# A change to a kernel

A Trainium2 kernel in Tile for eight cores. Each change is traced through the code before it is run; then its result is given, and at the end why.

## The inputs

From the reference program:

~~~python
kernel_name = 'mk_xattn_seq_d1_seqx_r2_59d396'
~~~

The reference program's inputs, by name, type and shape, before any split over the cores:

~~~text
x: bfloat16 [16, 100, 640]
ctx_768: bfloat16 [16, 722, 384]
L0_xattn_Wq: bfloat16 [640, 640]
L0_xattn_Wk: bfloat16 [384, 640]
L0_xattn_Wv: bfloat16 [384, 640]
L0_xattn_Wq_ca: bfloat16 [4, 640]
L0_xattn_Wk_ca: bfloat16 [384, 640]
L0_xattn_Wv_ca: bfloat16 [384, 640]
L0_xattn_Wout: bfloat16 [640, 640]
L0_xattn_b_out: bfloat16 [640]
~~~

## The kernel

This version passes the check below.

~~~python
import numpy as np
import ml_dtypes
import concourse.bass as bass
from concourse import mybir
from concourse.bass_isa import ReduceOp
from concourse.libnrt import get_dma_mask_from_physical, logical_to_physical_core_id
from concourse.libnrt import PhysicalAddress
F32 = mybir.dt.float32
BF16 = mybir.dt.bfloat16
ACT = mybir.ActivationFunctionType
ALU = mybir.AluOpType
AX = mybir.AxisListType
ENG = mybir.EngineType
B = 2
S = 100
H = 640
C = 384
NH = 8
D = 80
NK = 718
NT = 4
KT = 6
KOFF = [0, 128, 256, 384, 512, 590]
SCALE = float(D) ** -0.5
PIECES = []
for _j in range(5):
    for _h in range(NH):
        lo, hi = max(128 * _j, D * _h), min(128 * _j + 128, D * _h + D)
        if lo < hi:
            PIECES.append((_j, _h))
NP = len(PIECES)
def input_shard_spec():
    chip = ("core_a", "core_b", "hbm")
    return {"x": (chip, None, None), "ctx_768": (chip, None, None)}
def _masks():
    p = np.arange(128)
    mq = np.zeros((128, NP), np.float32)
    for i, (j, h) in enumerate(PIECES):
        mq[(128 * j + p) // D == h, i] = SCALE
    mh = np.zeros((128, 5, NH), np.float32)
    for j in range(5):
        for h in range(NH):
            mh[(128 * j + p) // D == h, j, h] = 1.0
    b, r, h, t = p // 64, (p // 32) % 2, (p // 4) % 8, p % 4
    mr = np.zeros((128, B, NH), np.float32)
    mv = np.zeros((128, NH), np.float32)
    for hh in range(NH):
        for bb in range(B):
            mr[(b == bb) & (r == 0) & (h == hh), bb, hh] = SCALE
        mv[h == hh, hh] = 1.0
    tail = (p >= 50).astype(np.float32).reshape(128, 1)
    return np.concatenate(
        [mq, mh.reshape(128, -1), mr.reshape(128, -1), mv, tail], axis=1
    ).astype(np.float32)
def _sel():
    idx = np.linspace(0, C - 1, S).astype(np.int64)
    s = np.zeros((C, S), np.float32)
    s[idx, np.arange(S)] = 1.0
    return s.reshape(3, 128, S).transpose(1, 0, 2).reshape(128, 3 * S)
def kernel(tc, ins, outs):
    nc = tc.nc
    x, ctx = ins["x"], ins["ctx_768"]
    out = outs[0]
    cst16 = np.concatenate([np.eye(128, dtype=np.float32), _sel()], axis=1)
    cst16_d = nc.inline_tensor(cst16.astype(ml_dtypes.bfloat16), name="cst16")
    cst32_d = nc.inline_tensor(_masks(), name="cst32")
    NM = NP + 40 + 16 + 8 + 1
    with (
        tc.tile_pool(name="w", bufs=1) as wp,
        tc.tile_pool(name="wk", bufs=2) as kp,
        tc.psum_pool(name="ps", bufs=2) as pp,
    ):
        def persist(shape, dtype, name):
            return wp.tile(shape, dtype, name=name)
        ctxn = [persist([128, KT, C], BF16, f"ctxn{b}") for b in range(B)]
        cst = persist([128, 128 + 3 * S], BF16, "cst")
        msk = persist([128, NM], F32, "msk")
        wk = persist([128, 3, H], BF16, "wk")
        wv = persist([128, 3, H], BF16, "wv")
        wq = persist([128, 5, H], BF16, "wq")
        wo = persist([128, 5, H], BF16, "wo")
        wkca = persist([128, 3, H], BF16, "wkca")
        wvca = persist([128, 3, H], BF16, "wvca")
        wqca = persist([128, H], BF16, "wqca")
        xna = persist([S, B, H], BF16, "xna")
        xn = [xna[:, b, :] for b in range(B)]
        carep = persist([128, C], BF16, "carep")
        xa = [persist([S, NH, D + 1], BF16, f"xa{b}") for b in range(B)]
        bias = persist([S, H], BF16, "bias")
        ident = cst[:, 0:128]
        def sel(c):
            return cst[:, 128 + c * S : 128 + (c + 1) * S]
        o = 0
        mq = msk[:, o : o + NP]
        o += NP
        mh = msk[:, o : o + 40].rearrange("p (j h) -> p j h", j=5)
        o += 40
        mr = msk[:, o : o + 16].rearrange("p (b h) -> p b h", b=B)
        o += 16
        mv = msk[:, o : o + 8]
        o += 8
        mtail = msk[:, o : o + 1]
        def load_ctx(b, eng):
            eng.dma_start(
                out=ctxn[b][:, 0:5, :],
                in_=ctx[b, 0:640, :].rearrange("(t p) c -> p t c", p=128),
            )
            eng.dma_start(out=ctxn[b][0:82, 5, :], in_=ctx[b, 640:722, :])
        def load_w(t, name, eng):
            eng.dma_start(out=t[:], in_=ins[name][:, :].rearrange("(k p) n -> p k n", p=128))
        junk = persist([128, 512], BF16, "junk")
        nc.vector.memset(junk[:], 0.0)
        nc.vector.memset(wqca[:], 0.0)
        nc.scalar.dma_start(out=cst[:, 0:128], in_=cst16_d[:, 0:128])
        load_ctx(0, nc.sync)
        load_w(wk, "L0_xattn_Wk", nc.sync)
        nc.scalar.dma_start(out=xna[:], in_=x[:, :, :].rearrange("b s h -> s b h"))
        nc.scalar.dma_start(out=msk[:], in_=cst32_d[:, :])
        load_w(wq, "L0_xattn_Wq", nc.sync)
        for b in range(B):
            nc.scalar.dma_start(
                out=carep[b * 64 : b * 64 + 64, :],
                in_=ctx[b, NK : NK + NT, :].unsqueeze(0).to_broadcast([16, NT, C]),
            )
        nc.scalar.dma_start(out=wqca[0:NT, :], in_=ins["L0_xattn_Wq_ca"][:, :])
        nc.sync.dma_start(
            out=bias[:], in_=ins["L0_xattn_b_out"][:].unsqueeze(0).to_broadcast([S, H])
        )
        nc.sync.dma_start(out=cst[:, 128:], in_=cst16_d[:, 128:])
        load_w(wv, "L0_xattn_Wv", nc.sync)
        load_ctx(1, nc.sync)
        load_w(wkca, "L0_xattn_Wk_ca", nc.sync)
        load_w(wvca, "L0_xattn_Wv_ca", nc.sync)
        load_w(wo, "L0_xattn_Wout", nc.sync)
        ctxT = [persist([128, 3, NK + NT], BF16, f"ctxT{b}") for b in range(B)]
        kT = [persist([128, 5, NK], BF16, f"kT{b}") for b in range(B)]
        vv = [persist([128, KT, NH, D + 1], BF16, f"vv{b}") for b in range(B)]
        xT = persist([128, 5, B * S], BF16, "xT")
        qm = persist([128, NP, B, S], BF16, "qm")
        pT = [
            [persist([128, KT, 128], BF16, f"pT{b}_{h}") for h in range(NH)]
            for b in range(B)
        ]
        p1T = [persist([S, NH, 128], BF16, f"p1T{b}") for b in range(B)]
        xb = [persist([S, H], F32, f"xb{b}") for b in range(B)]
        p2c = [persist([S, 128], BF16, f"p2c{b}") for b in range(B)]
        p2T = [persist([128, S], BF16, f"p2T{b}") for b in range(B)]
        recv = [persist([S, 7, H], BF16, f"recv{b}") for b in range(B)]
        res = [persist([S, H], BF16, f"res{b}") for b in range(B)]
        for b in range(B):
            for h in range(NH):
                nc.vector.memset(pT[b][h][:, :, S:128], 0.0)
            nc.gpsimd.memset(p1T[b][:, :, S:128], 0.0)
            nc.gpsimd.memset(p2c[b][:], 0.0)
            nc.gpsimd.memset(vv[b][:, 0:5, :, D : D + 1], 1.0)
            nc.gpsimd.memset(xa[b][:, :, D : D + 1], 1.0)
        nc.gpsimd.memset(recv[0][:].rearrange("p b c -> p (b c)").bitcast(F32), 0.0)
        nc.vector.memset(recv[1][:].rearrange("p b c -> p (b c)").bitcast(F32), 0.0)
        for b in range(B):
            nc.gpsimd.tensor_copy(
                vv[b][:, 5, :, D : D + 1], mtail.unsqueeze(1).to_broadcast([128, NH, 1])
            )
            nc.gpsimd.tensor_copy(
                xa[b][:, :, 0:D], xn[b].rearrange("p (h d) -> p h d", h=NH)
            )
        def g_tile(dtype=F32):
            return pp.tile(
                [128, 512 if dtype == F32 else 1024], dtype, name="g", tag="g", bufs=4
            )
        def s_tile():
            return pp.tile([128, 2, 512], F32, name="s", tag="s", bufs=2)
        def copy(eng, o_, i_):
            if eng is nc.scalar:
                nc.scalar.copy(o_, i_)
            else:
                nc.vector.tensor_copy(o_, i_)
        mm = nc.tensor.matmul
        def st_ctxT(b, c, eng):
            ps = g_tile(BF16)
            for t in range(KT):
                n = 128 if t < 5 else 82
                nc.tensor.transpose(
                    ps[:, t * 128 : t * 128 + n],
                    ctxn[b][0:n, t, c * 128 : c * 128 + 128],
                    ident[0:n, 0:n],
                )
            copy(eng, ctxT[b][:, c, :], ps[:, 0 : NK + NT])
        def st_k(b, j, *engs):
            for half in range(2):
                ps = g_tile()
                for c in range(3):
                    mm(
                        ps[:, 0:359],
                        wk[:, c, j * 128 : j * 128 + 128],
                        ctxT[b][:, c, half * 359 : half * 359 + 359],
                        start=(c == 0),
                        stop=(c == 2),
                    )
                copy(engs[half], kT[b][:, j, half * 359 : half * 359 + 359], ps[:, 0:359])
        def st_v(b, t, *engs):
            for half in range(2):
                ps = g_tile()
                eng = engs[half]
                for c in range(3):
                    mm(
                        ps[:, 0:320],
                        ctxT[b][:, c, KOFF[t] : KOFF[t] + 128],
                        wv[:, c, half * 320 : half * 320 + 320],
                        start=(c == 0),
                        stop=(c == 2),
                    )
                o_ = vv[b][:, t, half * 4 : half * 4 + 4, 0:D]
                i_ = ps[:, 0:320].rearrange("p (h d) -> p h d", h=4)
                if t < 5:
                    copy(eng, o_, i_)
                elif eng is nc.scalar:
                    nc.scalar.activation(o_, i_, ACT.Copy, scale=mtail)
                else:
                    nc.vector.tensor_scalar(o_, i_, mtail, None, ALU.mult)
        def st_xT():
            ps = g_tile(BF16)
            for b in range(B):
                for k in range(5):
                    nc.tensor.transpose(
                        ps[:, k * 200 + b * S : k * 200 + b * S + S],
                        xn[b][:, k * 128 : k * 128 + 128],
                        ident[0:S, 0:S],
                    )
            copy(nc.vector, xT[:].rearrange("p k n -> p (k n)"), ps[:, 0:1000])
        def st_q(j):
            ps = g_tile()
            for k in range(5):
                mm(
                    ps[:, 0:200],
                    wq[:, k, j * 128 : j * 128 + 128],
                    xT[:, k, :],
                    start=(k == 0),
                    stop=(k == 4),
                )
            idx = [i for i, (jj, _) in enumerate(PIECES) if jj == j]
            p0, n = idx[0], len(idx)
            nc.vector.tensor_tensor(
                qm[:, p0 : p0 + n, :, :].rearrange("p n b q -> p n (b q)"),
                ps[:, 0:200].unsqueeze(1).to_broadcast([128, n, 200]),
                mq[:, p0 : p0 + n].unsqueeze(2).to_broadcast([128, n, 200]),
                ALU.mult,
            )
        pend = {}
        def st_s(b, h):
            ps = s_tile()
            pcs = [(i, j) for i, (j, hh) in enumerate(PIECES) if hh == h]
            for t in range(KT):
                for n, (i, j) in enumerate(pcs):
                    mm(
                        ps[:, t // 3, (t % 3) * S : (t % 3) * S + S],
                        kT[b][:, j, KOFF[t] : KOFF[t] + 128],
                        qm[:, i, b, :],
                        start=(n == 0),
                        stop=(n == len(pcs) - 1),
                    )
            mx = kp.tile([128, S], F32, name="mx", bufs=3)
            nc.vector.tensor_reduce(
                mx[:],
                ps[:, :, 0:300].rearrange("p a (t q) -> p q a t", t=3),
                AX.XY,
                ALU.max,
            )
            gx = kp.tile([128, S], F32, name="gx", bufs=3)
            nc.gpsimd.partition_all_reduce(gx[:], mx[:], 128, ReduceOp.max)
            pend[(b, h)] = (ps, gx)
        def st_e(b, h):
            ps, gx = pend.pop((b, h))
            sd = kp.tile([128, KT, S], F32, name="sd", bufs=3)
            nc.vector.tensor_tensor(
                sd[:].rearrange("p (a t) q -> p a t q", a=2),
                ps[:, :, 0:300].rearrange("p a (t q) -> p a t q", t=3),
                gx[:].unsqueeze(1).unsqueeze(1).to_broadcast([128, 2, 3, S]),
                ALU.subtract,
            )
            pend[(b, h)] = sd
        def st_x(b, h):
            sd = pend.pop((b, h))
            nc.scalar.activation(pT[b][h][:, :, 0:S], sd[:], ACT.Exp)
        hs = [None] * B
        hsT = [None] * B
        def st_pv(b, heads):
            ps = g_tile()
            if heads[0] == 0:
                hs[b] = kp.tile([S, H], BF16, name="hs")
            for i, h in enumerate(heads):
                for t in range(KT):
                    mm(
                        ps[:, i * 81 : i * 81 + 81],
                        pT[b][h][:, t, :],
                        vv[b][:, t, h, :],
                        start=(t == 0),
                        stop=(t == KT - 1),
                    )
            norm(ps, hs[b][:, heads[0] * D : (heads[-1] + 1) * D], len(heads))
        def norm(ps, dst, n):
            o4 = ps[0:S, 0 : n * 81].rearrange("p (h d) -> p h d", h=n)
            ri = kp.tile([S, n, 1], F32, name=f"ri{n}")
            nc.vector.reciprocal(ri[:], o4[:, :, D : D + 1])
            nc.vector.tensor_tensor(
                dst.rearrange("p (h d) -> p h d", h=n),
                o4[:, :, 0:D],
                ri[:].to_broadcast([S, n, D]),
                ALU.mult,
            )
        def st_hsT(b, js, eng):
            ps = g_tile()
            if js[0] == 0:
                hsT[b] = kp.tile([128, 5, S], BF16, name="hsT")
            n = len(js)
            for i, j in enumerate(js):
                mm(
                    ps[:, i * S : i * S + S],
                    hs[b][:, j * 128 : j * 128 + 128],
                    ident[0:S, 0:S],
                    start=True,
                    stop=False,
                )
                mm(
                    ps[:, i * S : i * S + S],
                    v2bd[:, j * 128 : j * 128 + 128],
                    p2T[b][:],
                    start=False,
                    stop=True,
                )
            copy(
                eng,
                hsT[b][:, js[0] : js[0] + n, :].rearrange("p j q -> p (j q)"),
                ps[:, 0 : n * S],
            )
        wps = {}
        def st_wo(b, half, js):
            if js[0] == 0:
                wps[(b, half)] = g_tile()
            ps2 = wps[(b, half)]
            hf = slice(half * 320, half * 320 + 320)
            for j in js:
                mm(
                    ps2[0:S, 0:320],
                    hsT[b][:, j, :],
                    wo[:, j, hf],
                    start=(j == 0),
                    stop=(j == 4),
                )
            if js[-1] == 4:
                nc.vector.tensor_tensor(
                    res[b][:, hf], ps2[0:S, 0:320], xb[b][:, hf], ALU.add
                )
        caT = persist([128, 3, 128], BF16, "caT")
        wbd = persist([128, 5, 4, NH, NT], BF16, "wbd")
        caG = [persist([128, NH, S], BF16, f"caG{b}") for b in range(B)]
        zf = persist([128, B * S], F32, "zf")
        zz_l = persist([128, S], BF16, "zz_l")
        p1 = [None] * B
        hh1 = [None] * B
        k2bd = [persist([128, 5, NH, NT], BF16, f"k2bd{b}") for b in range(B)]
        v2bd = persist([128, H], BF16, "v2bd")
        hs1T = persist([128, 5, B * S], BF16, "hs1T")
        q2T = persist([128, 5, B * S], BF16, "q2T")
        def ca_T():
            psx = g_tile(BF16)
            for c in range(3):
                nc.tensor.transpose(
                    psx[:, c * 128 : c * 128 + 128], carep[:, c * 128 : c * 128 + 128], ident
                )
            copy(nc.scalar, caT[:].rearrange("p c n -> p (c n)"), psx[:, 0:384])
        def ca_w():
            ps = g_tile()
            for j in range(5):
                mm(
                    ps[:, j * NT : j * NT + NT],
                    wqca[:, j * 128 : j * 128 + 128],
                    ident[:, 0:NT],
                    start=True,
                    stop=True,
                )
            for r in range(4):
                nc.vector.tensor_tensor(
                    wbd[:, :, r, :, :],
                    ps[:, 0:20].rearrange("p (j t) -> p j t", j=5).unsqueeze(2).to_broadcast([128, 5, NH, NT]),
                    mh.unsqueeze(3).to_broadcast([128, 5, NH, NT]),
                    ALU.mult,
                )
        def ca_g():
            ps = g_tile()
            for c in range(3):
                mm(ps[:, 0:S], caT[:, c, :], sel(c), start=(c == 0), stop=(c == 2))
            copy(nc.scalar, zz_l[:], ps[:, 0:S])
        def ca_z():
            ps = g_tile()
            for j in range(5):
                mm(
                    ps[:, 0:200],
                    wbd[:, j, :, :, :].rearrange("p r h t -> p (r h t)"),
                    xT[:, j, :],
                    start=(j == 0),
                    stop=(j == 4),
                )
            copy(nc.scalar, zf[:], ps[:, 0:200])
        def ca_m(b):
            nc.vector.tensor_tensor(
                caG[b][:],
                zf[:, b * S : b * S + S].unsqueeze(1).to_broadcast([128, NH, S]),
                mr[:, b, :].unsqueeze(2).to_broadcast([128, NH, S]),
                ALU.mult,
            )
        def st_xb(b):
            nc.vector.tensor_tensor(xb[b][:], xn[b], bias[:], ALU.add)
        def warm(n):
            ps = g_tile()
            for _ in range(n):
                mm(ps[:], junk[:, 0:128], junk[:], start=True, stop=True)
        def ca_kv():
            ps = g_tile()
            for j in range(5):
                for c in range(3):
                    mm(
                        ps[:, j * 8 : j * 8 + 8],
                        wkca[:, c, j * 128 : j * 128 + 128],
                        caT[:, c, :].rearrange("p (b g t) -> p b g t", b=B, g=16)[:, :, 0, :],
                        start=(c == 0),
                        stop=(c == 2),
                    )
            for b in range(B):
                nc.vector.tensor_tensor(
                    k2bd[b][:],
                    ps[:, 0:40].rearrange("p (j b t) -> p j b t", j=5, b=B)[:, :, b, :].unsqueeze(2).to_broadcast([128, 5, NH, NT]),
                    mh.unsqueeze(3).to_broadcast([128, 5, NH, NT]),
                    ALU.mult,
                )
        def ca_v():
            for half in range(2):
                ps = g_tile()
                for c in range(3):
                    mm(
                        ps[:, 0:320],
                        caT[:, c, :],
                        wvca[:, c, half * 320 : half * 320 + 320],
                        start=(c == 0),
                        stop=(c == 2),
                    )
                nc.vector.tensor_tensor(
                    v2bd[:, half * 320 : half * 320 + 320].rearrange("p (h d) -> p h d", h=4),
                    ps[:, 0:320].rearrange("p (h d) -> p h d", h=4),
                    mv[:, half * 4 : half * 4 + 4].unsqueeze(2).to_broadcast([128, 4, D]),
                    ALU.mult,
                )
        def ca_s1(b, half):
            if half == 0:
                p1[b] = kp.tile([S, NH, S], BF16, name="p1")
            if True:
                ps = g_tile()
                mm(
                    ps[0:S, 0:400],
                    zz_l[:],
                    caG[b][:, half * 4 : half * 4 + 4, :].rearrange("p h q -> p (h q)"),
                    start=True,
                    stop=True,
                )
                v = ps[0:S, 0:400].rearrange("p (h k) -> p h k", h=4)
                m1 = kp.tile([S, 4], F32, name="m1")
                nc.vector.tensor_reduce(m1[:], v, AX.X, ALU.max, negate=True)
                for hh in range(4):
                    nc.scalar.activation(
                        p1[b][:, half * 4 + hh, :],
                        v[:, hh, :],
                        ACT.Exp,
                        bias=m1[:, hh : hh + 1],
                    )
        def ca_p1T(b):
            ps = g_tile(BF16)
            for h in range(NH):
                nc.tensor.transpose(ps[0:S, h * S : h * S + S], p1[b][:, h, :], ident[0:S, 0:S])
            copy(
                nc.scalar,
                p1T[b][:, :, 0:S],
                ps[0:S, 0:800].rearrange("p (h q) -> p h q", h=NH),
            )
        def ca_hs1(b):
            hh1[b] = kp.tile([S, H], BF16, name="h1")
            for half in range(2):
                ps = g_tile()
                for hh in range(4):
                    h = half * 4 + hh
                    mm(
                        ps[:, hh * 81 : hh * 81 + 81],
                        p1T[b][:, h, :],
                        xa[b][:, h, :],
                        start=True,
                        stop=True,
                    )
                norm(ps, hh1[b][:, half * 320 : half * 320 + 320], 4)
        def ca_hs1T(b):
            h1 = hh1[b]
            ps2 = g_tile(BF16)
            for k in range(5):
                nc.tensor.transpose(
                    ps2[:, k * S : k * S + S], h1[:, k * 128 : k * 128 + 128], ident[0:S, 0:S]
                )
            copy(
                nc.scalar,
                hs1T[:, :, b * S : b * S + S],
                ps2[:, 0:500].rearrange("p (k q) -> p k q", k=5),
            )
        def ca_q2(j):
            ps = g_tile()
            for k in range(5):
                mm(
                    ps[:, 0:200],
                    wq[:, k, j * 128 : j * 128 + 128],
                    hs1T[:, k, :],
                    start=(k == 0),
                    stop=(k == 4),
                )
            nc.scalar.mul(q2T[:, j, :], ps[:, 0:200], SCALE)
        def ca_s2():
            ps = g_tile()
            for b in range(B):
                for j in range(5):
                    mm(
                        ps[0:S, b * 32 : b * 32 + 32],
                        q2T[:, j, b * S : b * S + S],
                        k2bd[b][:, j, :, :].rearrange("p h t -> p (h t)"),
                        start=(j == 0),
                        stop=(j == 4),
                    )
            v = ps[0:S, 0:64].rearrange("p (g t) -> p g t", t=NT)
            m2 = kp.tile([S, 16], F32, name="m2")
            nc.vector.tensor_reduce(m2[:], v, AX.X, ALU.max)
            e2 = kp.tile([S, 16, NT], F32, name="e2")
            nc.vector.tensor_tensor(
                e2[:], v, m2[:].unsqueeze(2).to_broadcast([S, 16, NT]), ALU.subtract
            )
            nc.scalar.activation(e2[:], e2[:], ACT.Exp)
            l2 = kp.tile([S, 16], F32, name="l2")
            nc.vector.tensor_reduce(l2[:], e2[:], AX.X, ALU.add)
            r2 = kp.tile([S, 16], F32, name="r2")
            nc.vector.reciprocal(r2[:], l2[:])
            for b in range(B):
                nc.vector.tensor_tensor(
                    p2c[b][:, b * 64 : b * 64 + 32].rearrange("p (g t) -> p g t", t=NT),
                    e2[:, b * 8 : b * 8 + 8, :],
                    r2[:, b * 8 : b * 8 + 8].unsqueeze(2).to_broadcast([S, 8, NT]),
                    ALU.mult,
                )
        def ca_p2T():
            ps2 = g_tile(BF16)
            for b in range(B):
                nc.tensor.transpose(ps2[:, b * S : b * S + S], p2c[b][:], ident[0:S, 0:S])
            for b in range(B):
                copy(nc.scalar, p2T[b][:], ps2[:, b * S : b * S + S])
        groups = [list(range(8))]
        def send(cc, b):
            sem = cc.sems[b]
            for arm in tc.SwitchCoreId([ENG.Pool], n=512):
                rank = arm.logical % 8
                base = arm.logical - rank
                def phys(r):
                    return logical_to_physical_core_id(base + r, arm.node_id_4)
                root = PhysicalAddress.from_phys(phys(0), node_id=arm.node_id_4)
                if rank != 0:
                    cc.remote_dma(
                        recv[b][:, rank - 1, :],
                        res[b][:],
                        remote_sem=sem,
                        pid=root.pnc,
                        routing_id=arm.pa.rid,
                        dma_engine_mask=get_dma_mask_from_physical(arm.pa.phys, phys(0)),
                    )
                else:
                    total = sum(
                        get_dma_mask_from_physical(phys(r), phys(0)).bit_count()
                        for r in range(1, 8)
                    )
                    cc.wait_entry_barrier(synchronizes=[recv[0][:], recv[1][:]])
                    cc.wait_inc(sem, total, acquire=[recv[b][:]])
            nc.scalar.dma_start(out=out[b, :, :], in_=res[b][:])
            nc.sync.dma_start(
                out=out[2:16, :, :].rearrange("(r b) q n -> b q r n", b=B)[b],
                in_=recv[b][:],
            )
        V, A = nc.vector, nc.scalar
        with tc.collective(replica_groups=groups, shared_outs=[recv[0][:], recv[1][:]], sems=2) as cc:
            with tc.manual_schedule(engines={ENG.PE, ENG.DVE, ENG.Activation, ENG.Pool}):
                warm(16)
                st_ctxT(0, 0, A)
                st_ctxT(0, 1, V)
                st_ctxT(0, 2, A)
                st_k(0, 0, A, V)
                st_xT()
                st_k(0, 1, A, V)
                st_k(0, 2, A, V)
                st_q(0)
                st_q(1)
                ca_T()
                ca_w()
                st_s(0, 0)
                st_q(2)
                st_k(0, 3, A, A)
                ca_g()
                st_e(0, 0)
                st_s(0, 1)
                st_q(3)
                st_x(0, 0)
                st_v(0, 0, A, A)
                st_xb(0)
                st_e(0, 1)
                st_s(0, 2)
                st_k(0, 4, A, A)
                st_x(0, 1)
                st_q(4)
                ca_z()
                st_e(0, 2)
                st_s(0, 3)
                st_v(0, 1, A, A)
                st_x(0, 2)
                st_xb(1)
                st_v(0, 2, A, A)
                st_e(0, 3)
                st_s(0, 4)
                st_v(0, 3, A, A)
                st_x(0, 3)
                ca_m(0)
                st_ctxT(1, 0, A)
                st_e(0, 4)
                st_s(0, 5)
                st_ctxT(1, 1, A)
                st_x(0, 4)
                ca_m(1)
                st_v(0, 4, A, A)
                st_e(0, 5)
                st_s(0, 6)
                st_ctxT(1, 2, V)
                st_x(0, 5)
                st_v(0, 5, A, A)
                st_k(1, 0, A, V)
                st_e(0, 6)
                st_s(0, 7)
                st_k(1, 1, A, A)
                st_x(0, 6)
                ca_s1(0, 0)
                st_e(0, 7)
                st_s(1, 0)
                st_k(1, 2, A, A)
                st_x(0, 7)
                ca_s1(0, 1)
                st_e(1, 0)
                st_s(1, 1)
                ca_s1(1, 0)
                st_x(1, 0)
                st_k(1, 3, A, A)
                ca_p1T(0)
                st_e(1, 1)
                st_s(1, 2)
                ca_s1(1, 1)
                st_x(1, 1)
                st_k(1, 4, A, A)
                st_e(1, 2)
                st_s(1, 3)
                ca_hs1(0)
                st_x(1, 2)
                ca_p1T(1)
                st_v(1, 0, A, A)
                st_e(1, 3)
                st_s(1, 4)
                ca_hs1(1)
                st_x(1, 3)
                ca_hs1T(0)
                st_pv(0, (0, 1, 2, 3, 4))
                st_e(1, 4)
                st_s(1, 5)
                st_pv(0, (5, 6, 7))
                st_x(1, 4)
                ca_hs1T(1)
                ca_kv()
                st_v(1, 1, A, A)
                st_e(1, 5)
                st_s(1, 6)
                ca_q2(0)
                ca_q2(1)
                ca_v()
                st_x(1, 5)
                ca_q2(2)
                ca_q2(3)
                ca_q2(4)
                st_e(1, 6)
                st_s(1, 7)
                st_v(1, 2, A, A)
                ca_s2()
                st_x(1, 6)
                st_v(1, 3, A, A)
                st_e(1, 7)
                ca_p2T()
                st_v(1, 4, A, V)
                st_x(1, 7)
                st_hsT(0, (0, 1, 2), V)
                st_hsT(0, (3, 4), A)
                st_wo(0, 0, range(5))
                st_v(1, 5, A, V)
                st_wo(0, 1, range(5))
                st_pv(1, (0, 1, 2, 3, 4))
                st_pv(1, (5, 6, 7))
                st_hsT(1, (0, 1, 2), A)
                st_wo(1, 0, (0, 1, 2))
                st_wo(1, 1, (0, 1, 2))
                st_hsT(1, (3, 4), A)
                st_wo(1, 0, (3, 4))
                st_wo(1, 1, (3, 4))
            send(cc, 0)
            send(cc, 1)
~~~

## The check

Each version is built for the chip and then run in the instruction-level simulator with its race detector on. The run must end, and the outputs must be finite and agree with the reference within bounds. A version can fail by a data race, a semaphore race, a deadlock, NaN or inf, wrong values, a read of memory that it has not written, or a refusal by the build. The simulator fills memory that was never written with NaN and refuses most reads of bytes that still belong to an earlier tile. Tile gives a tile its slot at its first write; tiles of one tag take their slots in the order in which the code first writes them, while other ready work may be reordered; a deadlock over slots is found when the kernel is built. The race detector takes semaphore waits and drains, with what follows from them, as order. Queue order serves between TensorE's matmuls and transposes, except in the row-tile case below; on another engine it does not order a compute instruction's write after an earlier compute instruction's read, whatever the distance. It also counts as data races, when nothing orders them, two engines on one PSUM bank and 32-partition quadrant, reads included; two matmuls from different row tiles of one tiling mode into one bank and quadrant; and two Pool instructions in which different Q7 cores both read or both write the same 16 partitions, the cores being counted from each operand's start partition. A wait on an engine's compute instruction covers its earlier compute instructions. Most reads of SBUF or PSUM bytes last written under another tensor's name are refused, padding included.

## Change 1, to the kernel above

~~~diff
--- before.py
+++ after.py
@@ -173,9 +173,9 @@
             if eng is nc.scalar:
                 nc.scalar.copy(o_, i_)
             else:
-                nc.vector.tensor_copy(o_, i_)
+                eng.tensor_copy(o_, i_)
         mm = nc.tensor.matmul
-        def st_ctxT(b, c, eng):
+        def st_ctxT(b, c, eng, split=False):
             ps = g_tile(BF16)
             for t in range(KT):
                 n = 128 if t < 5 else 82
@@ -184,7 +184,11 @@
                     ctxn[b][0:n, t, c * 128 : c * 128 + 128],
                     ident[0:n, 0:n],
                 )
-            copy(eng, ctxT[b][:, c, :], ps[:, 0 : NK + NT])
+            if split:
+                copy(nc.vector, ctxT[b][:, c, 0:384], ps[:, 0:384])
+                copy(nc.scalar, ctxT[b][:, c, 384 : NK + NT], ps[:, 384 : NK + NT])
+            else:
+                copy(eng, ctxT[b][:, c, :], ps[:, 0 : NK + NT])
         def st_k(b, j, *engs):
             for half in range(2):
                 ps = g_tile()
@@ -583,13 +587,13 @@
                 out=out[2:16, :, :].rearrange("(r b) q n -> b q r n", b=B)[b],
                 in_=recv[b][:],
             )
-        V, A = nc.vector, nc.scalar
+        V, A, P = nc.vector, nc.scalar, nc.gpsimd
         with tc.collective(replica_groups=groups, shared_outs=[recv[0][:], recv[1][:]], sems=2) as cc:
             with tc.manual_schedule(engines={ENG.PE, ENG.DVE, ENG.Activation, ENG.Pool}):
-                warm(16)
+                warm(11)
                 st_ctxT(0, 0, A)
                 st_ctxT(0, 1, V)
-                st_ctxT(0, 2, A)
+                st_ctxT(0, 2, V, True)
                 st_k(0, 0, A, V)
                 st_xT()
                 st_k(0, 1, A, V)
@@ -606,99 +610,99 @@
                 st_s(0, 1)
                 st_q(3)
                 st_x(0, 0)
-                st_v(0, 0, A, A)
+                st_v(0, 0, A, P)
                 st_xb(0)
                 st_e(0, 1)
                 st_s(0, 2)
-                st_k(0, 4, A, A)
+                st_k(0, 4, A, P)
                 st_x(0, 1)
                 st_q(4)
                 ca_z()
                 st_e(0, 2)
                 st_s(0, 3)
-                st_v(0, 1, A, A)
+                st_v(0, 1, A, P)
                 st_x(0, 2)
-                st_xb(1)
-                st_v(0, 2, A, A)
+                ca_m(0)
+                st_v(0, 2, A, P)
                 st_e(0, 3)
                 st_s(0, 4)
-                st_v(0, 3, A, A)
+                st_v(0, 3, A, P)
                 st_x(0, 3)
-                ca_m(0)
+                ca_m(1)
                 st_ctxT(1, 0, A)
                 st_e(0, 4)
                 st_s(0, 5)
                 st_ctxT(1, 1, A)
                 st_x(0, 4)
-                ca_m(1)
-                st_v(0, 4, A, A)
+                st_ctxT(1, 2, V)
+                st_v(0, 4, A, P)
+                st_xb(1)
                 st_e(0, 5)
                 st_s(0, 6)
-                st_ctxT(1, 2, V)
+                st_k(1, 0, A, P)
                 st_x(0, 5)
-                st_v(0, 5, A, A)
-                st_k(1, 0, A, V)
+                ca_s1(0, 0)
+                st_v(0, 5, A, V)
                 st_e(0, 6)
                 st_s(0, 7)
-                st_k(1, 1, A, A)
+                st_k(1, 1, A, P)
                 st_x(0, 6)
-                ca_s1(0, 0)
+                ca_s1(0, 1)
                 st_e(0, 7)
                 st_s(1, 0)
-                st_k(1, 2, A, A)
+                ca_s1(1, 0)
                 st_x(0, 7)
-                ca_s1(0, 1)
+                st_k(1, 2, A, P)
+                ca_p1T(0)
                 st_e(1, 0)
                 st_s(1, 1)
-                ca_s1(1, 0)
+                ca_s1(1, 1)
                 st_x(1, 0)
-                st_k(1, 3, A, A)
-                ca_p1T(0)
+                st_k(1, 3, A, P)
+                ca_hs1(0)
                 st_e(1, 1)
                 st_s(1, 2)
-                ca_s1(1, 1)
+                ca_p1T(1)
                 st_x(1, 1)
-                st_k(1, 4, A, A)
+                st_k(1, 4, A, P)
+                ca_hs1T(0)
                 st_e(1, 2)
                 st_s(1, 3)
-                ca_hs1(0)
+                st_pv(0, (0, 1, 2, 3, 4))
                 st_x(1, 2)
-                ca_p1T(1)
-                st_v(1, 0, A, A)
+                ca_hs1(1)
                 st_e(1, 3)
                 st_s(1, 4)
-                ca_hs1(1)
+                st_pv(0, (5, 6, 7))
                 st_x(1, 3)
-                ca_hs1T(0)
-                st_pv(0, (0, 1, 2, 3, 4))
+                ca_hs1T(1)
+                ca_kv()
+                ca_q2(0)
+                ca_q2(1)
                 st_e(1, 4)
                 st_s(1, 5)
-                st_pv(0, (5, 6, 7))
+                ca_q2(2)
+                ca_q2(3)
                 st_x(1, 4)
-                ca_hs1T(1)
-                ca_kv()
-                st_v(1, 1, A, A)
+                st_v(1, 0, A, P)
+                ca_q2(4)
                 st_e(1, 5)
                 st_s(1, 6)
-                ca_q2(0)
-                ca_q2(1)
+                st_v(1, 1, A, P)
+                ca_s2()
                 ca_v()
                 st_x(1, 5)
-                ca_q2(2)
-                ca_q2(3)
-                ca_q2(4)
+                st_v(1, 2, A, P)
                 st_e(1, 6)
                 st_s(1, 7)
-                st_v(1, 2, A, A)
-                ca_s2()
+                ca_p2T()
+                st_v(1, 3, A, P)
                 st_x(1, 6)
-                st_v(1, 3, A, A)
                 st_e(1, 7)
-                ca_p2T()
-                st_v(1, 4, A, V)
-                st_x(1, 7)
                 st_hsT(0, (0, 1, 2), V)
                 st_hsT(0, (3, 4), A)
+                st_v(1, 4, A, P)
+                st_x(1, 7)
                 st_wo(0, 0, range(5))
                 st_v(1, 5, A, V)
                 st_wo(0, 1, range(5))
~~~

### Trace

1. Hunks in order.
 - `copy`: the else branch goes from `nc.vector.tensor_copy(o_, i_)` to `eng.tensor_copy(o_, i_)`; it touches every PSUM evacuation made through `copy`.
 - `st_ctxT`: gains `split`, which replaces one copy of 722 columns by two, over 0:384 and 384:722, of one "g" tile and `ctxT[b]`.
 - `V, A, P = nc.vector, nc.scalar, nc.gpsimd`: a third engine name.
 - `warm(11)` for `warm(16)`; `st_ctxT(0, 2, V, True)`.
 - The schedule: many `st_v` and `st_k` calls take `P` as second engine, and `ca_m`, `st_xb`, `ca_s1`, `ca_p1T`, `ca_hs1`, `ca_hs1T`, `st_pv`, `ca_kv`, `ca_q2`, `ca_s2`, `ca_p2T` move. Tags "g" (4 buffers), "s" (2) and the `kp` tags are touched in a new order; semaphores are not.

2. `copy`, with the old engines. For `A` the test `eng is nc.scalar` holds and nothing changes. For `V`, `eng.tensor_copy` is `nc.vector.tensor_copy`, the same instruction. The hunk alters a result only for a third engine, so the call sites with `P` decide it.

3. `st_ctxT(0, 2, V, True)`. Do the two copies cover the range? 0:384 plus 384:722 is 722 columns, and NK + NT = 722. The six transposes write columns 0..127 up to 640..721, so every column read is written. The tile is `[128, 1024]` BF16, 2048 bytes, one bank. VectorE and ScalarE then both read one bank and quadrant. The Trainium skill's PSUM page counts even read against read from two engines as a collision. The bank tracker serializes any same-bank pair of two engines within a tensor, and this is one tensor, so they are ordered. Column 384 is at byte 768, aligned for BF16. Both copies write disjoint columns of `ctxT[0]` in SBUF. This place is sound.

4. `warm(11)`. The matmuls write `junk` products into a tile that nobody reads, each with `start=True`. Eleven in place of sixteen leaves all values as they were.

5. First use of `P` in the schedule: `st_v(0, 0, A, P)`. By hand: `engs = (nc.scalar, nc.gpsimd)`, t = 0.
 - half 0: `ps = g_tile()`, three matmuls into `ps[:, 0:320]`, `eng` is `nc.scalar`, `copy` issues `nc.scalar.copy`.
 - half 1: `ps = g_tile()`, matmuls again, `eng = engs[1]`, which is `nc.gpsimd`. `o_ = vv[0][:, 0, 4:8, 0:D]`, `i_ = ps[:, 0:320].rearrange("p (h d) -> p h d", h=4)`. As t < 5, `copy(eng, o_, i_)` runs; `eng is nc.scalar` is false, so `eng.tensor_copy(o_, i_)` is `nc.gpsimd.tensor_copy` with `i_` as source.

 Question: in which memory is `i_`? `g_tile` does `pp.tile(...)` and `pp` is `tc.psum_pool(name="ps", bufs=2)`. The source is PSUM. May Pool read it? The Trainium skill's PSUM page says that GpSimd can neither read nor write PSUM, and that an instruction on it with a PSUM operand is turned down by the compiler back end's verifier. The engine has no PSUM port. Could the builder move it to another engine? Only `nc.any` operations are routed by Tile; `nc.gpsimd` names the engine outright. The operand is illegal on this engine.

6. Does the old code ever do this? Pool's compute instructions there are memsets of `p1T`, `p2c`, `vv`, `xa`, `recv`, copies from `mtail` and `xn` (SBUF), and `partition_all_reduce(gx[:], mx[:], ...)` on SBUF tiles; its sends take `res` to `recv`, also in SBUF. None has a PSUM operand. The illegal read is new.

7. Second form: `st_k(0, 4, A, P)`. half 1 issues `copy(engs[1], kT[0][:, 4, 359:718], ps[:, 0:359])`, again a Pool copy from PSUM. A middle case, `st_k(1, 2, A, P)`, and the last, `st_v(1, 4, A, P)`, are alike. `st_v(0, 5, A, V)` and `st_v(1, 5, A, V)` avoid `P`, so the `tensor_scalar` branch keeps VectorE. All `P` sites carry the same fault, on straight Python code with no condition on the core.

8. Data order after the moves, batch 0. `ca_m(0)` reads `zf`, which `ca_z` wrote just before `st_e(0, 2)`; now it stands after `st_x(0, 2)`, still later. `ca_m(1)` follows at `st_x(0, 3)`. `ca_s1(0, 0)` needs `zz_l` from `ca_g` and `caG[0]`, both earlier. `st_s(0, 6)` covers columns 480..559, so j = 3 and 4; `st_k(0, 4, ...)` is traced before. `st_xb(1)` precedes the first `st_wo(1, ...)`. No reader is ahead of its writer.

9. Batch 1. `st_ctxT(1, 2, V)` precedes `st_k(1, 0, ...)`. `st_s(1, 0)` needs j = 0; `st_s(1, 1)` j = 0, 1; `st_s(1, 3)` j = 1, 2; `st_s(1, 4)` j = 2, 3; each `st_k` is traced before its user. `st_pv(0, (0, 1, 2, 3, 4))` follows `st_v(0, 5, A, V)` and `st_x(0, 7)`. `ca_hs1(0)` follows `ca_p1T(0)`, `ca_hs1T(0)` follows `ca_hs1(0)`, and `ca_q2(0)` follows `ca_hs1T(1)`. `ca_s2` follows `ca_kv` and `ca_q2(4)`. `st_hsT(0, ...)` reads `v2bd` and `p2T[0]`, written by `ca_v` and `ca_p2T` ahead of it. These close.

10. Slots. Could the reorder close a slot cycle? "s": each `st_s(b, h)` follows the `st_e` of the head before, so at most one "s" tile is pending when the next is first written, against 2. "sd" has one or two live against 3. "g": each stage's tiles are evacuated within the stage except the `wps` pair, at most two held against 4. `p1` and `h1` have two tiles on two buffers each. No cycle shows.

11. Weighing. The reorder, the split copy and the shorter warm-up hold. The `P` arguments put `nc.gpsimd.tensor_copy` on a PSUM tile, met while the kernel is being built, before any simulated instruction; it does not depend on a schedule. The forecast is that the build refuses the kernel on the Pool copy from PSUM, first at the second half of `st_v(0, 0, A, P)`.

Verdict before the run: the build refuses it (chance of passing: 2 in 100).

### Result

The version was refused by the build.

~~~text
ValueError: I-399 (InstTensorCopy): ins[0], tensor 'g_395', is in PSUM, which the Pool engine (nc.gpsimd) cannot read or write, and the compiler refuses it. Issue this instruction on nc.vector or nc.scalar, or give it a tensor in SBUF
~~~

## Trying a fix

Step 5 already found this fault. I-399, InstTensorCopy, is a Pool copy whose ins[0], 'g_395', is a tile of tag "g" from the PSUM pool. Binding `P` to `nc.vector` cures all sixteen `P` calls and still takes those halves off `nc.scalar`.

~~~diff
--- before.py
+++ after.py
@@ -588,5 +588,5 @@
                 in_=recv[b][:],
             )
-        V, A, P = nc.vector, nc.scalar, nc.gpsimd
+        V, A, P = nc.vector, nc.scalar, nc.vector
         with tc.collective(replica_groups=groups, shared_outs=[recv[0][:], recv[1][:]], sems=2) as cc:
             with tc.manual_schedule(engines={ENG.PE, ENG.DVE, ENG.Activation, ENG.Pool}):
~~~

VectorE may read PSUM, so every `copy` has a legal engine. Each "g" tile is still evacuated inside its stage, with at most three live against 4 buffers, and no space is added. The new risk is a fault in the reordered schedule or the split copy that the refusal hid; the writers of `kT`, `vv`, `p1T`, `q2T` and `p2T` all stand before their readers, so a pass is very likely. Chance of passing: 93 in 100.

The patched version passed the check.

The pass confirms that the patch cures the fault; the patched version was not run on a chip. It gives up Pool as third engine. ScalarE, as at `st_k(1, 1, A, A)` before, would also do. "still takes those halves off `nc.scalar`" holds for fourteen: `st_k(1, 0, A, V)` and `st_v(1, 4, A, V)` had VectorE. "Each "g" tile is still evacuated inside its stage": the `wps` pair of batch 1 outlives its first `st_wo` calls, and the `warm` tile is never read.

## Why change 1 failed

The rule that decides the case is on the Trainium skill's PSUM page: GpSimd can neither read nor write PSUM. Before the change two things protected these copies: no call handed `nc.gpsimd` to `copy`, and its else branch named `nc.vector` outright. The message names no call; the second half of `st_v(0, 0, A, P)`, first in program order, is likely the one. The patched version keeps `eng.tensor_copy`, which `V` and `P` both turn into `nc.vector.tensor_copy`.

On a chip. The build refuses this version, so no program exists and nothing reaches a chip.

The trace in hindsight. Step 5 decided it: it followed `engs[1]` to Pool and `i_` to the PSUM pool. Step 6 showed that the earlier Pool work used only SBUF operands. Step 7 carried the fault to the `st_k` calls.

Step 10 has a wrong count: ""sd" has one or two live against 3". Tested against the code, every `st_x` stands before the next `st_e`, so in program order one is live at most. It also leaves out the `warm` tile, which no instruction evacuates. The conclusion about slots stands. Step 7 gives a wrong reason for the `tensor_scalar` branch: its else arm names `nc.vector` outright, so it would stay on VectorE with `P` as well.

The patched version keeps the split copy, `warm(11)` and the new order. Its pass agrees with steps 3, 4, 8, 9 and 10 on these for the simulator, though no run tested one of them alone. No second fault appeared.

To carry over. When an instruction, or a helper that issues one, is given `nc.gpsimd`, follow every operand it reads or writes to its pool: if one is in a PSUM pool, Pool cannot execute the instruction.
